# Tidying of names, semaphore lists and one scratch tile across the four sections of a raw Bass attention, MLP and fusion kernel

A Trainium2 kernel in raw Bass, reviewed for correctness before it was run.

## The reference

~~~python
import numpy as np
import jax
import jax.numpy as jnp
def _softmax(x, axis=-1):
    return jax.nn.softmax(x, axis=axis)
def _gelu(x):
    return jax.nn.gelu(x, approximate=True)
def _silu(x):
    return jax.nn.silu(x)
def _sigmoid(x):
    return jax.nn.sigmoid(x)
def _layernorm(x, axis=-1, eps=1e-05):
    m = jnp.mean(x, axis=axis, keepdims=True)
    v = jnp.var(x, axis=axis, keepdims=True)
    return (x - m) / jnp.sqrt(v + eps)
def _scatter_add(tgt, idx, src, axis=0):
    return tgt.at[idx].add(src)
def _segment_sum(src, seg, n):
    return jax.ops.segment_sum(src, seg, n)
kernel_name = 'mk_xattn_seq_d2_seqx_r8_a9d9ee'
def setup_inputs(seed: int=0):
    np.random.seed(seed)
    _w = jnp.asarray
    def _rec_inputs():
        import jax
        import jax.numpy as jnp
        _rk = jax.random.key(seed)
        x = 7.22e-05 + 1 * jax.random.normal(jax.random.fold_in(_rk, 1), (8, 256, 256), jnp.float32)
        _lenS = 256 - jax.random.randint(jax.random.fold_in(_rk, 7), (8,), 0, max(1, 256 // 4) + 1, jnp.int32)
        _lenS2 = 1601 - jax.random.randint(jax.random.fold_in(_rk, 8), (8,), 0, max(1, 1601 // 4) + 1, jnp.int32)
        _ctx_1024P = jax.random.normal(jax.random.fold_in(_rk, 11), (8, 16, 128), jnp.float32)
        _ctx_1024c = jax.random.dirichlet(jax.random.fold_in(_rk, 511), 0.3 * jnp.ones((16,), jnp.float32), (8, 1601))
        _ctx_1024t = jnp.einsum('bsk,bkd->bsd', _ctx_1024c, _ctx_1024P)
        _ctx_1024t = _ctx_1024t * jax.lax.rsqrt(jnp.mean(jnp.square(_ctx_1024t)) + 1e-12) * 0.953939
        ctx_1024 = -0.000514642 + 1.00011 * (_ctx_1024t + 0.3 * jax.random.normal(jax.random.fold_in(_rk, 611), (8, 1601, 128), jnp.float32))
        pos_1xS = jnp.broadcast_to(jnp.arange(256, dtype=jnp.int32), (1, 256))
        _validS = jnp.arange(256)[None, :] < _lenS[:, None]
        _validS2 = jnp.arange(1601)[None, :] < _lenS2[:, None]
        _causal = jnp.tril(jnp.ones((256, 256), dtype=bool))
        mask_BxS_ik0 = jnp.where(jnp.broadcast_to(_validS[:, :], (8, 256)), 0, 1).astype(jnp.int32)
        return (x, ctx_1024, pos_1xS, mask_BxS_ik0)
    x, ctx_1024, pos_1xS, mask_BxS_ik0 = _rec_inputs()
    def _L0_xattn_setup():
        import jax, jax.numpy as jnp
        import numpy as np
        H = 256
        NH = 16
        HD = H // NH
        CH = 128
        CC = 128
        CHD = CC // NH
        I = 688
        B = 2
        L = 256
        LE = 128
        EPS = 1e-06
        def rms_norm(x, w):
            xf = x.astype(jnp.float32)
            var = jnp.mean(xf * xf, axis=-1, keepdims=True)
            return (w * (xf * jax.lax.rsqrt(var + EPS))).astype(x.dtype)
        def expert_mask(tt):
            vm = jnp.zeros(tt.shape, dtype=bool)
            vm = vm.at[:, :-1].set((tt[:, :-1] == 1) & (tt[:, 1:] == 1))
            return vm
        def rotate_half(x):
            d = x.shape[-1] // 2
            return jnp.concatenate([-x[..., d:], x[..., :d]], axis=-1)
        def apply_rotary(q, k, position_ids, seq_len):
            inv = 1.0 / 10000.0 ** (jnp.arange(0, HD, 2, dtype=jnp.float32) / HD)
            t = jnp.arange(seq_len, dtype=jnp.float32)
            freqs = jnp.outer(t, inv)
            emb = jnp.concatenate([freqs, freqs], axis=-1)
            cos = jnp.cos(emb)[position_ids][:, None].astype(q.dtype)
            sin = jnp.sin(emb)[position_ids][:, None].astype(q.dtype)
            return (q * cos + rotate_half(q) * sin, k * cos + rotate_half(k) * sin)
        def sdpa(q, k, v, causal):
            scale = 1.0 / np.sqrt(q.shape[-1])
            scores = jnp.einsum('bhqd,bhkd->bhqk', q * scale, k)
            if causal:
                mask = jnp.tril(jnp.ones((q.shape[-2], k.shape[-2]), dtype=bool))
                scores = jnp.where(mask, scores, jnp.finfo(jnp.float32).min)
            p = jax.nn.softmax(scores.astype(jnp.float32), axis=-1).astype(q.dtype)
            return jnp.einsum('bhqk,bhkd->bhqd', p, v)
        def heads(x, nh, hd):
            b, l, _ = x.shape
            return x.reshape(b, l, nh, hd).transpose(0, 2, 1, 3)
        key = jax.random.key(seed)
        ks = jax.random.split(key, 20)
        s = 0.02
        f32 = jnp.float32
        return {'hidden_states': jax.random.normal(ks[0], (B, L, H), f32), 'encoder_outputs': jax.random.normal(ks[1], (B, LE, CH), f32), 'token_type_ids': jax.random.randint(ks[2], (B, L), 0, 2, jnp.int32), 'position_ids': jnp.arange(L, dtype=jnp.int32)[None, :], 'ln_in_w': jnp.ones((H,), f32), 'ln_post_attn_w': jnp.ones((H,), f32), 'ln_post_cross_w': jnp.ones((H,), f32), 'v_qkv': jax.random.normal(ks[3], (H, 3 * H), f32) * s, 'l_qkv': jax.random.normal(ks[4], (H, 3 * H), f32) * s, 'v_dense': jax.random.normal(ks[5], (H, H), f32) * s, 'l_dense': jax.random.normal(ks[6], (H, H), f32) * s, 'cq_w': jax.random.normal(ks[7], (H, CC), f32) * s, 'ckv_w': jax.random.normal(ks[8], (CH, 2 * CC), f32) * s, 'cdense_w': jax.random.normal(ks[9], (CC, H), f32) * s, 'v_gate': jax.random.normal(ks[10], (H, I), f32) * s, 'v_up': jax.random.normal(ks[11], (H, I), f32) * s, 'v_down': jax.random.normal(ks[12], (I, H), f32) * s, 'l_gate': jax.random.normal(ks[13], (H, I), f32) * s, 'l_up': jax.random.normal(ks[14], (H, I), f32) * s, 'l_down': jax.random.normal(ks[15], (I, H), f32) * s}
    _L0_xattn_all = _L0_xattn_setup()
    _L0_xattn_in = {k: v for k, v in _L0_xattn_all.items() if k in ('ln_in_w', 'ln_post_attn_w', 'ln_post_cross_w', 'v_qkv', 'l_qkv', 'v_dense', 'l_dense', 'cq_w', 'ckv_w', 'cdense_w', 'v_gate', 'v_up', 'v_down', 'l_gate', 'l_up', 'l_down')}
    del _L0_xattn_all
    def _L1_xattn_setup():
        import jax, jax.numpy as jnp
        import numpy as np
        EPS = 1e-06
        def _rmsnorm(x, w):
            var = jnp.mean(jnp.square(x), axis=-1, keepdims=True)
            return x * jax.lax.rsqrt(var + EPS) * w
        key = jax.random.key(seed)
        ks = jax.random.split(key, 6)
        B, N, M = (4, 512, 256)
        d_model, memory_dim = (256, 128)
        hidden_states = jax.random.normal(ks[0], (B, N, d_model), dtype=jnp.float32)
        memory = jax.random.normal(ks[1], (B, M, memory_dim), dtype=jnp.float32)
        W_mem = jax.random.normal(ks[2], (d_model, memory_dim), dtype=jnp.float32) / np.sqrt(memory_dim)
        W_gate = jax.random.normal(ks[3], (d_model, 2 * d_model), dtype=jnp.float32) / np.sqrt(2 * d_model)
        b_gate = jax.random.normal(ks[4], (d_model,), dtype=jnp.float32) * 0.01
        norm_w = jnp.ones((d_model,), dtype=jnp.float32)
        return {'hidden_states': hidden_states, 'memory': memory, 'W_mem': W_mem, 'W_gate': W_gate, 'b_gate': b_gate, 'norm_w': norm_w}
    _L1_xattn_all = _L1_xattn_setup()
    _L1_xattn_in = {k: v for k, v in _L1_xattn_all.items() if k in ('W_mem', 'W_gate', 'b_gate', 'norm_w')}
    del _L1_xattn_all
    return {'x': x, 'ctx_1024': ctx_1024, 'pos_1xS': pos_1xS, 'mask_BxS_ik0': mask_BxS_ik0, 'L0_xattn_ln_in_w': _L0_xattn_in['ln_in_w'], 'L0_xattn_ln_post_attn_w': _L0_xattn_in['ln_post_attn_w'], 'L0_xattn_ln_post_cross_w': _L0_xattn_in['ln_post_cross_w'], 'L0_xattn_v_qkv': _L0_xattn_in['v_qkv'], 'L0_xattn_l_qkv': _L0_xattn_in['l_qkv'], 'L0_xattn_v_dense': _L0_xattn_in['v_dense'], 'L0_xattn_l_dense': _L0_xattn_in['l_dense'], 'L0_xattn_cq_w': _L0_xattn_in['cq_w'], 'L0_xattn_ckv_w': _L0_xattn_in['ckv_w'], 'L0_xattn_cdense_w': _L0_xattn_in['cdense_w'], 'L0_xattn_v_gate': _L0_xattn_in['v_gate'], 'L0_xattn_v_up': _L0_xattn_in['v_up'], 'L0_xattn_v_down': _L0_xattn_in['v_down'], 'L0_xattn_l_gate': _L0_xattn_in['l_gate'], 'L0_xattn_l_up': _L0_xattn_in['l_up'], 'L0_xattn_l_down': _L0_xattn_in['l_down'], 'L1_xattn_W_mem': _L1_xattn_in['W_mem'], 'L1_xattn_W_gate': _L1_xattn_in['W_gate'], 'L1_xattn_b_gate': _L1_xattn_in['b_gate'], 'L1_xattn_norm_w': _L1_xattn_in['norm_w']}
def reference(x, ctx_1024, pos_1xS, mask_BxS_ik0, L0_xattn_ln_in_w, L0_xattn_ln_post_attn_w, L0_xattn_ln_post_cross_w, L0_xattn_v_qkv, L0_xattn_l_qkv, L0_xattn_v_dense, L0_xattn_l_dense, L0_xattn_cq_w, L0_xattn_ckv_w, L0_xattn_cdense_w, L0_xattn_v_gate, L0_xattn_v_up, L0_xattn_v_down, L0_xattn_l_gate, L0_xattn_l_up, L0_xattn_l_down, L1_xattn_W_mem, L1_xattn_W_gate, L1_xattn_b_gate, L1_xattn_norm_w):
    import jax
    import jax.numpy as jnp
    def _L0_xattn_ref(hidden_states, encoder_outputs, token_type_ids, position_ids, ln_in_w, ln_post_attn_w, ln_post_cross_w, v_qkv, l_qkv, v_dense, l_dense, cq_w, ckv_w, cdense_w, v_gate, v_up, v_down, l_gate, l_up, l_down):
        import jax, jax.numpy as jnp
        import numpy as np
        H = 256
        NH = 16
        HD = H // NH
        CH = 128
        CC = 128
        CHD = CC // NH
        I = 688
        B = 2
        L = 256
        LE = 128
        EPS = 1e-06
        def rms_norm(x, w):
            xf = x.astype(jnp.float32)
            var = jnp.mean(xf * xf, axis=-1, keepdims=True)
            return (w * (xf * jax.lax.rsqrt(var + EPS))).astype(x.dtype)
        def expert_mask(tt):
            vm = jnp.zeros(tt.shape, dtype=bool)
            vm = vm.at[:, :-1].set((tt[:, :-1] == 1) & (tt[:, 1:] == 1))
            return vm
        def rotate_half(x):
            d = x.shape[-1] // 2
            return jnp.concatenate([-x[..., d:], x[..., :d]], axis=-1)
        def apply_rotary(q, k, position_ids, seq_len):
            inv = 1.0 / 10000.0 ** (jnp.arange(0, HD, 2, dtype=jnp.float32) / HD)
            t = jnp.arange(seq_len, dtype=jnp.float32)
            freqs = jnp.outer(t, inv)
            emb = jnp.concatenate([freqs, freqs], axis=-1)
            cos = jnp.cos(emb)[position_ids][:, None].astype(q.dtype)
            sin = jnp.sin(emb)[position_ids][:, None].astype(q.dtype)
            return (q * cos + rotate_half(q) * sin, k * cos + rotate_half(k) * sin)
        def sdpa(q, k, v, causal):
            scale = 1.0 / np.sqrt(q.shape[-1])
            scores = jnp.einsum('bhqd,bhkd->bhqk', q * scale, k)
            if causal:
                mask = jnp.tril(jnp.ones((q.shape[-2], k.shape[-2]), dtype=bool))
                scores = jnp.where(mask, scores, jnp.finfo(jnp.float32).min)
            p = jax.nn.softmax(scores.astype(jnp.float32), axis=-1).astype(q.dtype)
            return jnp.einsum('bhqk,bhkd->bhqd', p, v)
        def heads(x, nh, hd):
            b, l, _ = x.shape
            return x.reshape(b, l, nh, hd).transpose(0, 2, 1, 3)
        b, l, _ = hidden_states.shape
        vm = expert_mask(token_type_ids)[..., None]
        residual = hidden_states
        x = rms_norm(hidden_states, ln_in_w)
        mixed = jnp.where(vm, x @ v_qkv, x @ l_qkv)
        q, k, v = jnp.split(mixed, 3, axis=-1)
        q, k, v = (heads(q, NH, HD), heads(k, NH, HD), heads(v, NH, HD))
        q, k = apply_rotary(q, k, position_ids, l)
        ctx = sdpa(q, k, v, causal=True)
        ctx = ctx.transpose(0, 2, 1, 3).reshape(b, l, H)
        attn_out = jnp.where(vm, ctx @ v_dense, ctx @ l_dense)
        hidden_states = residual + attn_out
        ci = rms_norm(hidden_states, ln_post_cross_w)
        cq = heads(ci @ cq_w, NH, CHD)
        ckv = encoder_outputs @ ckv_w
        ck, cv = jnp.split(ckv, 2, axis=-1)
        ck, cv = (heads(ck, NH, CHD), heads(cv, NH, CHD))
        cctx = sdpa(cq, ck, cv, causal=False)
        cctx = cctx.transpose(0, 2, 1, 3).reshape(b, l, CC)
        hidden_states = hidden_states + cctx @ cdense_w
        mi = rms_norm(hidden_states, ln_post_attn_w)
        v_out = jax.nn.silu(mi @ v_gate) * (mi @ v_up) @ v_down
        l_out = jax.nn.silu(mi @ l_gate) * (mi @ l_up) @ l_down
        hidden_states = hidden_states + jnp.where(vm, v_out, l_out)
        return hidden_states
    def _L1_xattn_ref(hidden_states, memory, W_mem, W_gate, b_gate, norm_w):
        import jax, jax.numpy as jnp
        import numpy as np
        EPS = 1e-06
        def _rmsnorm(x, w):
            var = jnp.mean(jnp.square(x), axis=-1, keepdims=True)
            return x * jax.lax.rsqrt(var + EPS) * w
        D = hidden_states.shape[-1]
        memory_proj = jnp.einsum('bme,de->bmd', memory, W_mem)
        scores = jnp.einsum('bnd,bmd->bnm', hidden_states, memory_proj) / jnp.sqrt(jnp.float32(D))
        attn = jax.nn.softmax(scores, axis=-1)
        memory_context = jnp.einsum('bnm,bmd->bnd', attn, memory_proj)
        gate_input = jnp.concatenate([hidden_states, memory_context], axis=-1)
        gate = jax.nn.sigmoid(jnp.einsum('bnf,df->bnd', gate_input, W_gate) + b_gate)
        fused = hidden_states + gate * memory_context
        return _rmsnorm(fused, norm_w)
    x = _L0_xattn_ref(x, ctx_1024, mask_BxS_ik0, pos_1xS, L0_xattn_ln_in_w, L0_xattn_ln_post_attn_w, L0_xattn_ln_post_cross_w, L0_xattn_v_qkv, L0_xattn_l_qkv, L0_xattn_v_dense, L0_xattn_l_dense, L0_xattn_cq_w, L0_xattn_ckv_w, L0_xattn_cdense_w, L0_xattn_v_gate, L0_xattn_v_up, L0_xattn_v_down, L0_xattn_l_gate, L0_xattn_l_up, L0_xattn_l_down)
    x = _L1_xattn_ref(x, ctx_1024, L1_xattn_W_mem, L1_xattn_W_gate, L1_xattn_b_gate, L1_xattn_norm_w)
    return x
_drawn_inputs = setup_inputs
def setup_inputs(seed=0):
    import zlib
    import numpy as np
    out = dict(_drawn_inputs(seed))
    spreads = {'L0_xattn_ln_in_w': (1.0, 0.6),
     'L0_xattn_ln_post_attn_w': (1.0, 0.6),
     'L0_xattn_ln_post_cross_w': (1.0, 0.6),
     'L1_xattn_norm_w': (1.0, 0.2)}
    factors = {'L0_xattn_v_qkv': 8.0,
     'L0_xattn_l_qkv': 3.588,
     'L0_xattn_v_dense': 8.0,
     'L0_xattn_l_dense': 3.66,
     'L0_xattn_cq_w': 64.0,
     'L0_xattn_v_gate': 5.334,
     'L0_xattn_v_up': 5.25,
     'L0_xattn_v_down': 5.265,
     'L1_xattn_b_gate': 64.0,
     'L0_xattn_ckv_w': 3.067,
     'L0_xattn_cdense_w': 3.096}
    for name, (base, spread) in spreads.items():
        noise = np.random.default_rng([zlib.crc32(name.encode()), seed]).standard_normal(out[name].shape)
        drawn = base * np.exp(spread * noise) if base else spread * noise
        out[name] = jnp.asarray(drawn.astype(out[name].dtype))
    for name, factor in factors.items():
        out[name] = (out[name] * factor).astype(out[name].dtype)
    return out
~~~

## The kernel before

This version passed the check below.

Parts that the change does not touch are left out, as marked.

~~~python
from collections import namedtuple
from contextlib import ExitStack
import numpy as np
import concourse.bass as bass
from concourse import mybir
ALU = mybir.AluOpType
ACT = mybir.ActivationFunctionType
F32 = mybir.dt.float32
F32R = mybir.dt.float32r
BF16 = mybir.dt.bfloat16
I32 = mybir.dt.int32
AX_X = mybir.AxisListType.X
P = 128
B, L, H = 8, 256, 256
LE, CH = 1601, 128
NH = 16
HD, CHD = H // NH, CH // NH
FF = 688
EPS = 1e-6
T = L // P
C = H // P
KT = (LE + P - 1) // P
LAST = LE - (KT - 1) * P
NJ = (KT + 3) // 4
EVEN = LAST + LAST % 2
MASKED = -(2.0 ** 120)
# ... lines 27 to 33 left out
NCONST = CM0 + 2 * P
# ... lines 35 to 65 left out
def allocator(nc, ctx):
    def sb(name, shape, dt=F32):
        return ctx.enter_context(nc.sbuf_tensor(name, shape, dt))
    def ps(name, shape, dt=F32):
        return ctx.enter_context(nc.psum_tensor(name, shape, dt))
    return sb, ps
def semaphores(nc, ctx, *names):
    return namedtuple("Semaphores", names)(*[ctx.enter_context(nc.semaphore(name)) for name in names])
# ... lines 74 to 81 left out
MAXIMA = [(0, 4 * i, 4) for i in range(4)] + [(1, 2 * i, 2) for i in range(8)]
# ... lines 83 to 110 left out
                put("norm", 0, False)
        if attend and k == NH // 4:
            put("context", 0, False)
    if attend:
        put("context", 1, False)
    if front:
        put("values", 1)
    if ahead:
        for e in range(2):
            put("inputs", e)
    if attend:
        for t in range(T):
            put("out", t)
    return out, slots
PLAN1 = {k: plan1(*k) for k in ((1, 0, 0), (1, 1, 0), (1, 1, 1), (0, 1, 1), (0, 0, 1))}
Turn = namedtuple("Turn", "number parity")
def iterations1(eng, one):
    first = 0
    per = PLAN1[1, 1, 1][1]
    assert per % RING1 == 0
    def run(pair, s, parts, slot0, bank0):
        one(Turn(2 * pair + (s + 2), s), Turn(2 * pair + (s + 1), 1 - s), Turn(2 * pair + s, s), parts, slot0, bank0)
    for s, parts in enumerate(((1, 0, 0), (1, 1, 0))):
        run(-1, s, parts, first, first % RING1)
        first += PLAN1[parts][1]
    with eng.Fori(0, B // 2 - 1) as pair:
        for s in range(2):
            run(pair, s, (1, 1, 1), (2 * per) * pair + (first + per * s), first % RING1)
    first += per * (B - 2)
    for s, parts in enumerate(((0, 1, 1), (0, 0, 1))):
        run(B // 2 - 1, s, parts, first, first % RING1)
        first += PLAN1[parts][1]
def self_attention(nc, g, io):
    with ExitStack() as ctx:
        sb, ps = allocator(nc, ctx)
        ident16 = sb("ident16", [P, P], BF16)
        causal = sb("causal", [P, 2 * P], BF16)
# ... lines 148 to 171 left out
        qkh = sb("qkt_hi", [P, 4, L], F32R)
        qkl = sb("qkt_lo", [P, 4, L], F32R)
        vs = [sb(f"v_self_{s}", [P, T, NH // 2, 64]) for s in range(2)]
        qm = [sb(f"q_rows1_{s}", [P, NH, L], F32R) for s in range(2)]
        ks = [sb(f"k_rows1_{s}", [P, NH // 2, L], F32R) for s in range(2)]
        mx = sb("max1", [P, T, NH])
        mn = sb("neg_max1", [P, T, P], F32R)
        pr = sb("probs1", [P, 2, 8, 384])
        rden = sb("rden1", [P, 256])
        cx = sb("ctx1", [P, C, L])
        cxh = sb("ctx_hi1", [P, C, L], F32R)
        cxl = sb("ctx_lo1", [P, C, L], F32R)
        stage = pr[:, :, :, :].rearrange("p a b n -> p (a b n)")
        staged = [stage[:, i * C * 3 * H:(i + 1) * C * 3 * H].rearrange("p (c n) -> p c n", c=C) for i in range(2)]
        staged_d = [stage[:, (6 + i) * C * H:(7 + i) * C * H].rearrange("p (c n) -> p c n", c=C) for i in range(2)]
        m = semaphores(nc, ctx, "wq_loaded", "wd_loaded", "w1_hi", "w1_lo", "in_loaded", "next_loaded", "table_ready",
                       "pos_f", "picks", "cs_psum", "v_zero", "v_ones", "rows_init", "x_loaded", "work_ready", "work_free",
                       "ssq_ready", "var_ready", "rstd_ready", "rex_ready", "xe_ready", "xh_ready", "xl_ready",
                       "rot_parts", "rot_ready", "qkh_ready", "qkl_ready", "v_ready", "q_rows_ready", "k_rows_ready", "k_rows_begun", "mh_ready",
                       "ml_ready", "max_rows_part", "st_ready", "exp_done", "nd_ready", "rden_ready", "ctx_ready",
                       "cxh_ready", "cxl_ready", "res_v", "const_ready", "vm_ready")
        ident = g.const[:, ID0:ID0 + P]
        Q_ROWS, K_ROWS = 24 * 16, 12 * 16
        block = ctx.enter_context(nc.Block())
        @block.sync
        def _(sp):
            sp.dma_start(g.const[:, :], io["const"]).then_inc(m.in_loaded, 16)
            sp.dma_start(lnw[:, :], io["L0_xattn_ln_in_w"].rearrange("(c p) -> p c", p=P),
                         allow_slow_non_contiguous=True).then_inc(m.in_loaded, 16)
            for i, name in enumerate(("L0_xattn_v_qkv", "L0_xattn_l_qkv")):
                sp.dma_start(staged[i], io[name].rearrange("(c p) n -> p c n", p=P)).then_inc(m.wq_loaded, 16)
            sp.dma_start(posr[:, :], io["pos_1xS"].broadcast_to([P, L])).then_inc(m.in_loaded, 16)
            tt = io["mask_BxS_ik0"].rearrange("b (t p) -> p b t", p=P)
            sp.dma_start(g.tok[:, :].rearrange("p (b t) -> p b t", t=T), tt, allow_slow_non_contiguous=True).then_inc(m.in_loaded, 16)
            sp.wait_ge(m.const_ready, 1)
            nxt = io["mask_BxS_ik0"][:, 1:L]
            dst = g.tok_next[:, :].rearrange("p (b t) -> p b t", t=T)
            sp.dma_start(dst[:, :, 0], nxt[:, 0:P].rearrange("b p -> p b"), allow_slow_non_contiguous=True).then_inc(m.in_loaded, 16)
            sp.dma_start(dst[0:P - 1, :, 1], nxt[:, P:L - 1].rearrange("b p -> p b"), allow_slow_non_contiguous=True).then_inc(m.in_loaded, 16)
            for i, name in enumerate(("L0_xattn_v_dense", "L0_xattn_l_dense")):
                sp.dma_start(staged_d[i], io[name].rearrange("(c p) n -> p c n", p=P)).then_inc(m.wd_loaded, 16)
            def one(g2, f, b, parts, slot0, bank0):
                if not parts[1]:
                    return
                sp.wait_ge(m.qkl_ready, 2 * f.number + 1)
                qv = qm[f.parity][:, :, :].rearrange("p (a r e) n -> p a r e n", a=2, e=2).bitcast(F32)
                for blk, part in enumerate((qkh, qkh, qkl)):
                    for r in range(4):
                        for e in range(2):
                            to, src = 32 * blk + 16 * e, 32 * r + 16 * e
                            sp.dma_start(qv[to:to + 16, :, r, e, :],
                                         part[src:src + 16, 0:2, :].bitcast(F32)).then_inc(m.q_rows_ready, 16)
            iterations1(sp, one)
        @block.gpsimd
        def _(pool):
            pool.dma_start(g.x[:, 0:T, :], io["x"][0].rearrange("(t p) n -> p t n", p=P)).then_inc(m.x_loaded, 16)
            pool.dma_start(g.x[:, T:B * T, :], io["x"][1:B].rearrange("b (t p) n -> p (b t) n", p=P)).then_inc(m.x_loaded, 16)
            for s in range(2):
                nc.gpsimd.memset(vs[s][:, :, :, :], 0.0).then_inc(m.v_zero, 1)
            nc.gpsimd.memset(vones[:, :, :], 0.0).then_inc(m.v_zero, 1)
            pool.wait_ge(m.v_zero, 3)
            nc.gpsimd.memset(vones[:, 0, 0:16], 1.0).then_inc(m.v_ones, 1)
            nc.gpsimd.memset(vones[:, 1, 16:32], 1.0).then_inc(m.v_ones, 1)
            pool.wait_ge(m.const_ready, 5)
            def one(g2, f, b, parts, slot0, bank0):
                for what, k, slot in PLAN1[parts][0]:
                    if what == "norm":
                        pool.wait_ge(m.ssq_ready, 2 * g2.number + 2)
                        nc.gpsimd.tensor_tensor(var[:, :], ssq[:, :], g.eps[:, :], ALU.add).then_inc(m.var_ready, 1)
                        pool.wait_ge(m.var_ready, g2.number + 1)
# ... lines 242 to 540 left out
QUADS = NH // 4
ITEMS = 26
CHUNKS = 13
FRONT = 14
QC = NJ - 1
HOLD, LATE = 4, 2
# ... lines 547 to 599 left out
PLAN = {k: plan(*k) for k in ((1, 0, 0), (1, 1, 0), (1, 1, 1), (0, 1, 1), (0, 0, 1))}
# ... lines 601 to 618 left out
def cross_attention(nc, g, io):
    with ExitStack() as ctx:
# ... lines 621 to 645 left out
        kh = sb("ckt_hi", [P, LE], F32R)
        kl = sb("ckt_lo", [P, LE], F32R)
        vraw = enc
        va = [sb(f"v_cross_{s}", [P, KT, NH // 2, 2, 18]) for s in range(2)]
        mp = sb("max_parts2", [P, T, NH, NJ])
        mx = sb("max2", [P, T, NH])
        mn = sb("neg_max2", [P, T, P], F32R)
        mt = sb("neg_max_rows2", [P, L])
        pr = sb("probs2", [P, 4, 4, 256])
        stage = pr[:, 0:2, 0, :]
        accs = sb("acc_sb2", [P, QUADS, 2, 256])
        rden = sb("rden2", [P, L])
        cx = sb("ctx2", [P, L])
        cxh = sb("ctx_hi2", [P, L], F32R)
        cxl = sb("ctx_lo2", [P, L], F32R)
        m = semaphores(nc, ctx, "w2_loaded", "w2_hi", "w2_lo", "v_zeroed", "v_one", "rows_zero", "key_ones", "acc_zero", "work_ready", "work_free",
              "ssq_ready", "eps_added", "rstd_ready", "xs_ready", "xh_ready", "xl_ready", "qh_ready", "qb_ready",
              "qm_ready", "enc_loaded", "eh_ready", "kh_ready", "ks_ready00", "ks_ready01", "ks_ready02", "ks_ready03",
              "ks_ready10", "ks_ready11", "ks_ready12", "ks_ready13", "va_ready", "mx_ready", "mh_ready", "ml_ready",
              "mrow_ready", "st_ready", "exp_done", "pv_done", "acc_copied", "acc_used", "rden_ready", "cxh_ready",
              "cxl_ready")
        ks_ready = [[m.ks_ready00, m.ks_ready01, m.ks_ready02, m.ks_ready03],
                    [m.ks_ready10, m.ks_ready11, m.ks_ready12, m.ks_ready13]]
        ident = g.const[:, ID0:ID0 + P]
        NS = QUADS * CHUNKS
        DMA = 16
        def chunk(k):
            quad, r = divmod(k, CHUNKS)
            return quad, (4 * quad + r // QC if r < CHUNKS - 1 else None), r % QC
        def item(k):
            pair, r = divmod(k, ITEMS // 2)
            if r == ITEMS // 2 - 1:
                return pair // 2, 2 * pair, None, NJ - 1
            return pair // 2, 2 * pair + r // (T * QC), (r // QC) % T, r % QC
        def front_part(k):
            return ("x", 0) if k == 0 else ("q", 0) if k == 1 else (("t", "k", "v")[(k - 2) % 3], (k - 2) // 3)
# ... lines 682 to 685 left out
        def _(sp):
            sp.dma_start(lnw[:, :], io["L0_xattn_ln_post_cross_w"].rearrange("(c p) -> p c", p=P),
                         allow_slow_non_contiguous=True).then_inc(m.w2_loaded, DMA)
            sp.dma_start(stage[:, :, 0:CH], io["L0_xattn_cq_w"].rearrange("(c p) n -> p c n", p=P)).then_inc(m.w2_loaded, DMA)
            sp.dma_start(stage[:, 0, CH:2 * CH], io["L0_xattn_ckv_w"][:, 0:CH]).then_inc(m.w2_loaded, DMA)
            sp.dma_start(stage[:, 1, CH:2 * CH], io["L0_xattn_ckv_w"][:, CH:2 * CH]).then_inc(m.w2_loaded, DMA)
            sp.dma_start(cx[:, :], io["L0_xattn_cdense_w"]).then_inc(m.w2_loaded, DMA)
            def one(f, n, b, parts, slot0, bank0):
                if not parts[0]:
                    return
                i, s = f.number, f.parity
                if parts != (1, 0, 0):
                    sp.wait_ge(m.va_ready, 4 * i)
                load_encoder(i)
                sp.wait_ge(m.work_free, slot0 + (slot_of(parts, "front", 1) + 4))
                if parts != (1, 0, 0):
                    sp.wait_ge(m.qm_ready, 4 * i)
                for blk, part in enumerate((qh, qh, ql)):
                    for quad in range(QUADS):
                        sp.dma_start(qb[32 * blk:32 * blk + 32, quad, :].bitcast(F32),
                                     part[32 * quad:32 * quad + 32, :].bitcast(F32)).then_inc(m.qb_ready, DMA)
                sp.wait_ge(m.work_free, slot0 + (slot_of(parts, "front", FRONT - 2) + 4))
                for quad in range(QUADS):
                    if parts[2]:
                        sp.wait_ge(m.exp_done, NS * b.number + (CHUNKS * (quad + 1) + 2))
                    for blk, part in enumerate((kh, kl, kh)):
                        sp.dma_start(ks[s][32 * blk:32 * blk + 32, quad, :].bitcast(F32),
# ... lines 713 to 780 left out
        def _(act):
# ... lines 782 to 784 left out
            def one(f, n, b, parts, slot0, bank0):
                if parts[0]:
                    for t in range(T):
                        nc.scalar.activation(xs[:, t, :], g.x[:, 2 * f.number + t, :], ACT.Square, scale=H ** -0.5,
                                             accum_out=ssq[:, t:t + 1]).then_inc(m.ssq_ready, 1)
                for what, k, slot in PLAN[parts][0]:
                    if what == "scores":
                        act.wait_ge(m.st_ready, NS * b.number + (k + 1))
                        act.wait_ge(m.pv_done, NS * b.number + (k + 1))
                        rows = P if chunk(k)[1] is not None else LAST
                        nc.scalar.activation(pr[0:rows, k % 4], st[0:rows, k % 2], ACT.Exp,
                                             scale=CHD ** -0.5).then_inc(m.exp_done, 1)
                    elif what == "values" and k % CHUNKS == CHUNKS - 1:
                        if k == CHUNKS - 1:
                            act.wait_ge(m.acc_used, b.number + 1)
                        act.wait_ge(m.pv_done, NS * b.number + (k + 5))
                        nc.scalar.activation(accs[:, k // CHUNKS, :, :], acc[:, :, :], ACT.Copy).then_inc(m.acc_copied, 1)
                    elif what == "front":
                        front(f, parts, *front_part(k), work[:, (bank0 + slot) % 3, :], slot0 + (slot + 1))
                    elif what == "sums" and k == 1:
                        act.wait_ge(m.work_free, slot0 + (slot + 4))
                        nc.scalar.activation(cxh[:, :], cx[:, :], ACT.Copy).then_inc(m.cxh_ready, 1)
            def front(f, parts, kind, j, src, ready):
                if kind == "v":
# ... lines 809 to 811 left out
                if kind == "x":
                    for c in range(C):
                        nc.scalar.activation(xh[:, c, :], src[:, c * L:(c + 1) * L], ACT.Copy,
                                             scale=lnw[:, c:c + 1]).then_inc(m.xh_ready, 1)
                elif kind == "q":
                    nc.scalar.activation(qh[:, :], src[:, 0:L], ACT.Copy).then_inc(m.qh_ready, 2)
                elif kind == "t":
                    nc.scalar.activation(eh[:, j % 2, 0:w], src[:, 0:w], ACT.Copy).then_inc(m.eh_ready, 1)
                else:
                    if j == 0 and parts != (1, 0, 0):
                        for quad in range(QUADS):
                            before = f.before if f.parity else f.before - 1
                            act.wait_ge(ks_ready[1 - f.parity][quad], 3 * DMA * (before + 1))
                    nc.scalar.activation(kh[:, 512 * j:512 * j + w], src[:, 0:w], ACT.Copy).then_inc(m.kh_ready, 1)
            iterations(act, one)
        @block.vector
        def _(dve):
            nc.vector.tensor_copy(mn[:, :, :], g.zero[:, 0:1].unsqueeze(2).broadcast_to([P, T, P])).then_inc(m.rows_zero, 1)
            nc.vector.memset(acc[:, :, :], 0.0).then_inc(m.acc_zero, 1)
            dve.wait_ge(m.w2_loaded, 5 * DMA)
            pieces = ((wq_hi[:, :, :], wq_lo[:, :, :], stage[:, :, 0:CH]), (wkv_hi[:, 0:CH], wkv_lo[:, 0:CH], stage[:, 0, CH:2 * CH]),
                      (wkv_hi[:, CH:2 * CH], wkv_lo[:, CH:2 * CH], stage[:, 1, CH:2 * CH]), (wd_hi[:, :], wd_lo[:, :], cx[:, :]))
            for hi, lo, src in pieces:
                split_hi(nc, hi, src).then_inc(m.w2_hi, 1)
            dve.wait_ge(m.w2_hi, 4)
            for hi, lo, src in pieces:
                split_lo(nc, lo, src, hi).then_inc(m.w2_lo, 1)
            dve.wait_ge(m.rows_zero, 1)
            dve.wait_ge(m.w2_lo, 4)
            dve.sem_inc(m.work_free, 3)
            def one(f, n, b, parts, slot0, bank0):
                for what, k, slot in PLAN[parts][0]:
                    if what == "norm":
                        dve.wait_ge(m.rstd_ready, f.number + 1)
                        for t in range(T):
                            nc.vector.tensor_scalar(xs[:, t, :], g.x[:, 2 * f.number + t, :], rstd[:, t:t + 1], None,
                                                    ALU.mult).then_inc(m.xs_ready, 1)
                    if slot is not None:
                        src = work[:, (bank0 + slot) % 3, :]
                    if what == "max":
                        quad, h, t, j = item(k)
                        dve.wait_ge(m.work_ready, slot0 + (slot + 1))
                        if t is None:
# ... lines 855 to 861 left out
                    elif what in ("maxcol", "lastcol"):
                        of = n if what == "maxcol" else b
                        dve.wait_ge(m.work_ready, slot0 + (slot + 1))
                        if not (parts == (1, 1, 0) and k == 0):
                            dve.wait_ge(m.mrow_ready, 4 * of.number + k)
                        nc.vector.tensor_copy(mt[96:128, :], src[96:128, 0:L]).then_inc(m.work_free, 1)
                    elif what == "front":
# ... lines 869 to 876 left out
                    elif what == "out":
                        if k == 0:
                            dve.wait_ge(m.cxh_ready, b.number + 1)
                            split_lo(nc, cxl[:, :], cx[:, :], cxh[:, :]).then_inc(m.cxl_ready, 1)
                        dve.wait_ge(m.work_ready, slot0 + (slot + 1))
                        xt = g.x[:, 2 * b.number + k, :]
# ... lines 883 to 885 left out
                if parts == (1, 0, 0):
                    for rows in ks:
                        nc.vector.tensor_copy(rows[96:128, :, :],
                                              g.one[96:128, 0:1].unsqueeze(2).broadcast_to([32, QUADS, LE])).then_inc(m.key_ones, 1)
            def row_maxima(n, quad, slot0, last_slot):
                hs = slice(4 * quad, 4 * quad + 4)
                dve.wait_ge(m.work_free, slot0 + (last_slot + 4))
                nc.vector.reduce_max(mx[:, :, hs], mp[:, :, hs, :], AX_X).then_inc(m.mx_ready, 1)
                dve.wait_ge(m.mx_ready, 4 * n.number + (quad + 1))
                nc.vector.tensor_scalar(mn[:, :, 96 + 4 * quad:100 + 4 * quad], mx[:, :, hs], -1.0, None,
                                        ALU.mult).then_inc(m.mh_ready, 1)
                dve.wait_ge(m.mh_ready, 4 * n.number + (quad + 1))
                nc.vector.scalar_tensor_tensor(mn[:, :, 112 + 4 * quad:116 + 4 * quad], mx[:, :, hs], -1.0,
                                               mn[:, :, 96 + 4 * quad:100 + 4 * quad].bitcast(F32), ALU.mult,
                                               ALU.subtract).then_inc(m.ml_ready, 1)
            def front(f, n, parts, kind, j, src, ready):
                w = chunk_cols(j)
                if kind == "x":
                    dve.wait_ge(m.xh_ready, 2 * f.number + 2)
                    for c in range(C):
                        ins = nc.vector.scalar_tensor_tensor(xl[:, c, :], src[:, c * L:(c + 1) * L], lnw[:, c:c + 1],
                                                             xh[:, c, :].bitcast(F32), ALU.mult, ALU.subtract)
                        ins.then_inc(m.xl_ready if c == 0 else m.work_free, 1)
                elif kind == "q":
                    dve.wait_ge(m.qh_ready, 2 * f.number + 2)
                    nc.vector.tensor_tensor(ql[:, :], src[:, 0:L], qh[:, :].bitcast(F32), ALU.subtract).then_inc(m.work_free, 1)
                elif kind == "t":
                    dve.wait_ge(m.eh_ready, 4 * f.number + (j + 1))
                    nc.vector.tensor_tensor(el[:, j % 2, 0:w], src[:, 0:w], eh[:, j % 2, 0:w].bitcast(F32),
                                            ALU.subtract).then_inc(m.work_free, 1)
                elif kind == "k":
                    dve.wait_ge(m.kh_ready, 4 * f.number + (j + 1))
                    nc.vector.tensor_tensor(kl[:, 512 * j:512 * j + w], src[:, 0:w], kh[:, 512 * j:512 * j + w].bitcast(F32),
                                            ALU.subtract).then_inc(m.work_free, 1)
                else:
                    dve.wait_ge(m.work_ready, ready)
                    tiles = chunk_tiles(j)
                    rows = tile_rows(tiles[-1])
                    nc.vector.tensor_copy(vraw[0:rows, tiles[0]:tiles[-1] + 1, :],
                                          src[0:rows, 0:len(tiles) * CH].rearrange("p (k c) -> p k c", c=CH)).then_inc(m.work_free, 1)
            iterations(dve, one)
        @block.tensor
        def _(pe):
            pe.sem_inc(m.pv_done, 4)
            pe.sem_inc(m.acc_used, 1)
            pe.wait_ge(m.w2_lo, 4)
            pe.wait_ge(m.rows_zero, 1)
            pe.wait_ge(m.acc_zero, 1)
            pe.wait_ge(m.v_one, 4)
            def one(f, n, b, parts, slot0, bank0):
                for what, k, slot in PLAN[parts][0]:
                    if slot is not None:
                        dst = work[:, (bank0 + slot) % 3, :]
                        if what not in ("sums", "out", "maxcol", "lastcol") and what != "front":
                            pe.wait_ge(m.work_free, slot0 + (slot + 1))
                    if what == "max":
                        maxima(n, k, dst)
                    elif what in ("maxcol", "lastcol"):
                        pe.wait_ge(m.ml_ready, 4 * (n if what == "maxcol" else b).number + (k + 1))
                        pe.wait_ge(m.work_free, slot0 + (slot + 1))
                        for t in range(T):
                            last = nc.tensor.transpose(dst[:, t * P:(t + 1) * P], mn[:, t, :].bitcast(F32), ident)
# ... lines 948 to 955 left out
                    elif what == "sums":
                        if k == 0:
                            pe.wait_ge(m.acc_copied, 4 * b.number + 5)
                        pe.wait_ge(m.work_free, slot0 + (slot + 1))
                        for par in range(2):
# ... lines 961 to 969 left out
                    elif what == "out":
                        if k == 0:
                            pe.wait_ge(m.cxl_ready, b.number + 1)
                        pe.wait_ge(m.work_free, slot0 + (slot + 1))
                        terms = three(((cxh[:, k * P:(k + 1) * P], cxl[:, k * P:(k + 1) * P]), (wd_hi[:, :], wd_lo[:, :])))
# ... lines 975 to 1059 left out
FT = 6
FW = (FF + FT - 1) // FT
# ... lines 1062 to 1065 left out
def mlp(nc, g, io, loads, fw):
    with ExitStack() as ctx:
# ... lines 1068 to 1074 left out
        d_lo = sb("w_down_lo", [P, FT, 2 * H], F32R)
        lnw = sb("ln_mlp_w", [P, C])
        sq = sb("squares3", [P, T, H])
        ssq = sb("mean_squares3", [P, T])
        var = sb("variance3", [P, T])
        rstd = sb("rstd3", [P, T])
        rex = sb("rstd_by_expert3", [P, 2, T])
        xe = sb("x_by_expert3", [P, 2, T, H])
        xh = sb("xt_hi3", [P, 2, C, L], F32R)
        xl = sb("xt_lo3", [P, 2, C, L], F32R)
        th = sb("tanh3", [P, 2, L])
        sg = sb("gated3", [P, 2, L])
        pa = sb("act3", [P, FT, L])
        ah = sb("act_hi3", [P, FT, L], F32R)
        al = sb("act_lo3", [P, FT, L], F32R)
        m = semaphores(nc, ctx, "ln_loaded", "gu_loaded", "d_loaded", "gu_hi_ready", "gu_hi_act", "gu_lo_ready", "d_hi_ready", "d_lo_ready", "ssq_ready",
              "eps_added", "rstd_ready", "rex_ready", "xe_ready", "xh_ready", "xl_ready", "work_ready", "work_free",
              "th_ready", "sg_ready", "ah_ready", "al_ready", "res_v")
        ident = g.const[:, ID0:ID0 + P]
        FIRST = 2
        PIECES = [(slice(0, FW), slice(0, FT - 1)), (slice(0, ff_width(FT - 1)), slice(FT - 1, FT))]
        block = ctx.enter_context(nc.Block())
        width = ff_width
        def iterations(eng, one):
            with eng.Fori(0, B - 1) as b:
                one(b, True)
            one(B - 1, False)
        def slot(b, n):
            return SLOTS3 * b + (FIRST + n)
        def out_slot(t, ahead):
            return FT + (2 if ahead else 0) + t
        @block.sync
        def _(sp):
            sp.dma_start(lnw[:, :], io["L0_xattn_ln_post_attn_w"].rearrange("(c p) -> p c", p=P),
                         allow_slow_non_contiguous=True).then_inc(m.ln_loaded, 16)
            for e, x in enumerate("vl"):
                for u, name in enumerate(("gate", "up")):
                    sp.dma_start(raw_gu[:, e, u], io[f"L0_xattn_{x}_{name}"].rearrange("(c p) n -> p c n", p=P)).then_inc(m.gu_loaded, 16)
            for e, x in enumerate("vl"):
                wd = io[f"L0_xattn_{x}_down"]
                sp.dma_start(raw_d[0:FW, 0:FT - 1, e * H:(e + 1) * H],
                             wd[0:FW * (FT - 1), :].rearrange("(k p) n -> p k n", p=FW)).then_inc(m.d_loaded, 16)
                sp.dma_start(raw_d[0:width(FT - 1), FT - 1, e * H:(e + 1) * H], wd[FW * (FT - 1):FF, :]).then_inc(m.d_loaded, 16)
            sp.dma_start(fw.w_gate[:, :, :], io["L1_xattn_W_gate"].rearrange("(c p) n -> p c n", p=P)).then_inc(loads.w4, 16)
            sp.dma_start(fw.w_mem[:, :, :], io["L1_xattn_W_mem"].rearrange("(c p) n -> p c n", p=P)).then_inc(loads.w4, 16)
            sp.dma_start(fw.b_gate[:, :], io["L1_xattn_b_gate"].rearrange("(a n) -> a n", a=1).broadcast_to([P, H])).then_inc(loads.w4, 16)
            sp.dma_start(fw.norm_w[:, :], io["L1_xattn_norm_w"].rearrange("(a n) -> a n", a=1).broadcast_to([P, H])).then_inc(loads.w4, 16)
            rows = io["ctx_1024"][0]
            sp.dma_start(fw.enc0[:, 0:KT - 1, :], rows[0:(KT - 1) * P, :].rearrange("(k p) c -> p k c", p=P)).then_inc(loads.enc0, 16)
            sp.dma_start(fw.enc0[0:LAST, KT - 1, :], rows[(KT - 1) * P:LE, :]).then_inc(loads.enc0, 16)
        @block.gpsimd
        def _(pool):
            def norm(b):
                pool.wait_ge(m.ssq_ready, 2 * b + 2)
                nc.gpsimd.tensor_tensor(var[:, :], ssq[:, :], g.eps[:, :], ALU.add).then_inc(m.eps_added, 1)
                pool.wait_ge(m.eps_added, b + 1)
                nc.gpsimd.tensor_tensor(rstd[:, :], var[:, :], g.minus_half[:, :], ALU.pow).then_inc(m.rstd_ready, 1)
            norm(0)
            with pool.Fori(1, B) as b:
# ... lines 1134 to 1342 left out
def fusion(nc, g, io, loads, fw):
    with ExitStack() as ctx:
# ... lines 1345 to 1357 left out
        enc = [fw.enc0, sb("memory_1", [P, KT, CH])]
        xh = [sb(f"xt_hi4_{s}", [P, C, L], F32R) for s in range(2)]
        xl = [sb(f"xt_lo4_{s}", [P, C, L], F32R) for s in range(2)]
        qh = [sb(f"queries_hi_{s}", [P, L], F32R) for s in range(2)]
        ql = [sb(f"queries_lo_{s}", [P, L], F32R) for s in range(2)]
        eh = sb("memory_t_hi", [P, LE + 1], F32R)
        el = sb("memory_t_lo", [P, LE + 1], F32R)
        mp = sb("max_parts4", [P, T, NJ])
        mx = sb("max4", [P, T])
        nm = sb("neg_max4", [P, T])
        pr = sb("probs4", [P, T, LE])
        sums = sb("prob_sum_parts4", [P, T, NJ])
        total = sb("prob_sums4", [P, T])
        rt = sb("reciprocal_sums4", [P, T])
        pt = sb("probs_t4", [P, KT, L])
        tt = sb("memory_mix", [P, L])
        tth = sb("memory_mix_hi", [P, L], F32R)
        ttl = sb("memory_mix_lo", [P, L], F32R)
        cv = [sb(f"context_{s}", [P, T, H]) for s in range(2)]
        gp = sb("gate_part", [P, T, H])
        gs = [sb(f"gate_in_{s}", [P, T, H]) for s in range(2)]
        th = sb("tanh4", [P, T, H])
        fz = sb("gated_context", [P, T, H])
        fu = sb("fused", [P, T, H])
        sq = sb("squares4", [P, T, H])
        ssq = sb("mean_squares4", [P, T])
        var = sb("variance4", [P, T])
        rstd = sb("rstd4", [P, T])
        y = [sb(f"y_{s}", [P, T, H]) for s in range(2)]
        m = semaphores(nc, ctx, "pad_ready", "xc_ready", "gt_psum", "gt_ready", "m_psum", "mt_ready", "fold_ready", "w4_hi", "w4_lo", "enc_free", "xh_ready", "qh_ready", "eh_ready", "work_ready", "work_free", "st_ready",
              "mp_ready", "mx_ready", "nm_ready", "exp_done", "total_ready", "rt_ready", "tth_ready", "cv_ready", "gp_ready", "th_ready",
              "fz_ready", "fu_ready", "ssq_ready", "eps_added", "rstd_ready", "y_ready", "y_free", "stored")
        enc_loaded = [loads.enc0, loads.enc1]
        ident = g.const[:, ID0:ID0 + P]
        block = ctx.enter_context(nc.Block())
        def slot_of(parts, what, k):
            return next(s for w, n, s in PLAN4[parts][0] if (w, n) == (what, k))
        @block.sync
        def _(sp):
            def one(f, n, b, parts, slot0, bank0):
                if parts[0] and parts != (1, 0, 0):
                    if parts[2]:
                        sp.wait_ge(m.enc_free, 2 * f.number - 2)
                    src = io["ctx_1024"]
                    rows = src[f.number] if isinstance(f.number, int) else src[bass.ds(f.number, 1)].rearrange("a l c -> (a l) c")
                    dst, sem = enc[f.parity], enc_loaded[f.parity]
                    sp.dma_start(dst[:, 0:KT - 1, :], rows[0:(KT - 1) * P, :].rearrange("(k p) c -> p k c", p=P)).then_inc(sem, 16)
                    sp.dma_start(dst[0:LAST, KT - 1, :], rows[(KT - 1) * P:LE, :]).then_inc(sem, 16)
                if parts[2]:
                    sp.wait_ge(m.y_ready, 2 * b.number + 2)
                    out = io["out"]
                    dst = out[b.number] if isinstance(b.number, int) else out[bass.ds(b.number, 1)].rearrange("a l c -> (a l) c")
                    sp.dma_start(dst.rearrange("(t p) n -> p t n", p=P), y[b.parity][:, :, :]).then_inc(m.stored, 16)
                    sp.wait_ge(m.stored, 16 * b.number + 16)
                    sp.sem_inc(m.y_free, 1)
            sp.sem_inc(m.y_free, 2)
            iterations4(sp, one)
        @block.gpsimd
        def _(pool):
            def one(f, n, b, parts, slot0, bank0):
                for what, k, slot in PLAN4[parts][0]:
                    if what == "x" and k == 0:
                        if parts[1]:
                            pool.wait_ge(m.xh_ready, 2 * f.number)
                        nc.gpsimd.tensor_copy(xc[:, :, :], g.x[:, bass.ds(2 * f.number, 2), :]).then_inc(m.xc_ready, 1)
                    elif what == "finish":
                        pool.wait_ge(m.ssq_ready, 2 * b.number + 2)
                        nc.gpsimd.tensor_tensor(var[:, :], ssq[:, :], g.eps[:, :], ALU.add).then_inc(m.eps_added, 1)
                        pool.wait_ge(m.eps_added, b.number + 1)
                        nc.gpsimd.tensor_tensor(rstd[:, :], var[:, :], g.minus_half[:, :], ALU.pow).then_inc(m.rstd_ready, 1)
            iterations4(pool, one)
        @block.scalar
# ... lines 1430 to 1663 left out
_INS = ["x", "ctx_1024", "pos_1xS", "mask_BxS_ik0", "L0_xattn_ln_in_w", "L0_xattn_ln_post_attn_w",
# ... lines 1665 to 1668 left out
def kernel(**inputs):
# ... lines 1670 to 1673 left out
    for name in _INS:
        a = np.ascontiguousarray(inputs[name])
        arrays[f"in_{name}"] = a
        io[name] = nc.dram_tensor(f"in_{name}", a.shape, mybir.dt.from_np(a.dtype), kind="ExternalInput").ap()
    arrays["in_constants"] = constants()
    io["const"] = nc.dram_tensor("in_constants", (P, NCONST), F32, kind="ExternalInput").ap()
    io["out"] = nc.dram_tensor("out_0", (B, L, H), F32, kind="ExternalOutput").ap()
# ... lines 1681 to 1684 left out
~~~

## The change

The change clears away names that no longer carry anything. The semaphores `next_loaded`, `rden_ready` (cross attention only), `fold_ready` and `gp_ready` go, as does the fusion tile `tt`. `rows_zero` becomes `mn_zero`, after the tile whose zeroing it reports, and the tuple `Turn` becomes `Numbered`. The remaining semaphore lists are wrapped to one width, and no instruction, wait value or trip count is meant to change.

~~~diff
--- before.py
+++ after.py
@@ -122,15 +122,15 @@
         for t in range(T):
             put("out", t)
     return out, slots
 PLAN1 = {k: plan1(*k) for k in ((1, 0, 0), (1, 1, 0), (1, 1, 1), (0, 1, 1), (0, 0, 1))}
-Turn = namedtuple("Turn", "number parity")
+Numbered = namedtuple("Numbered", "number parity")
 def iterations1(eng, one):
     first = 0
     per = PLAN1[1, 1, 1][1]
     assert per % RING1 == 0
     def run(pair, s, parts, slot0, bank0):
-        one(Turn(2 * pair + (s + 2), s), Turn(2 * pair + (s + 1), 1 - s), Turn(2 * pair + s, s), parts, slot0, bank0)
+        one(Numbered(2 * pair + (s + 2), s), Numbered(2 * pair + (s + 1), 1 - s), Numbered(2 * pair + s, s), parts, slot0, bank0)
     for s, parts in enumerate(((1, 0, 0), (1, 1, 0))):
         run(-1, s, parts, first, first % RING1)
         first += PLAN1[parts][1]
     with eng.Fori(0, B // 2 - 1) as pair:
@@ -183,14 +183,14 @@
         cxl = sb("ctx_lo1", [P, C, L], F32R)
         stage = pr[:, :, :, :].rearrange("p a b n -> p (a b n)")
         staged = [stage[:, i * C * 3 * H:(i + 1) * C * 3 * H].rearrange("p (c n) -> p c n", c=C) for i in range(2)]
         staged_d = [stage[:, (6 + i) * C * H:(7 + i) * C * H].rearrange("p (c n) -> p c n", c=C) for i in range(2)]
-        m = semaphores(nc, ctx, "wq_loaded", "wd_loaded", "w1_hi", "w1_lo", "in_loaded", "next_loaded", "table_ready",
-                       "pos_f", "picks", "cs_psum", "v_zero", "v_ones", "rows_init", "x_loaded", "work_ready", "work_free",
+        m = semaphores(nc, ctx, "wq_loaded", "wd_loaded", "w1_hi", "w1_lo", "in_loaded", "table_ready", "pos_f",
+                       "picks", "cs_psum", "v_zero", "v_ones", "rows_init", "x_loaded", "work_ready", "work_free",
                        "ssq_ready", "var_ready", "rstd_ready", "rex_ready", "xe_ready", "xh_ready", "xl_ready",
-                       "rot_parts", "rot_ready", "qkh_ready", "qkl_ready", "v_ready", "q_rows_ready", "k_rows_ready", "k_rows_begun", "mh_ready",
-                       "ml_ready", "max_rows_part", "st_ready", "exp_done", "nd_ready", "rden_ready", "ctx_ready",
-                       "cxh_ready", "cxl_ready", "res_v", "const_ready", "vm_ready")
+                       "rot_parts", "rot_ready", "qkh_ready", "qkl_ready", "v_ready", "q_rows_ready", "k_rows_ready",
+                       "k_rows_begun", "mh_ready", "ml_ready", "max_rows_part", "st_ready", "exp_done", "nd_ready",
+                       "rden_ready", "ctx_ready", "cxh_ready", "cxl_ready", "res_v", "const_ready", "vm_ready")
         ident = g.const[:, ID0:ID0 + P]
         Q_ROWS, K_ROWS = 24 * 16, 12 * 16
         block = ctx.enter_context(nc.Block())
         @block.sync
@@ -657,14 +657,15 @@
         rden = sb("rden2", [P, L])
         cx = sb("ctx2", [P, L])
         cxh = sb("ctx_hi2", [P, L], F32R)
         cxl = sb("ctx_lo2", [P, L], F32R)
-        m = semaphores(nc, ctx, "w2_loaded", "w2_hi", "w2_lo", "v_zeroed", "v_one", "rows_zero", "key_ones", "acc_zero", "work_ready", "work_free",
-              "ssq_ready", "eps_added", "rstd_ready", "xs_ready", "xh_ready", "xl_ready", "qh_ready", "qb_ready",
-              "qm_ready", "enc_loaded", "eh_ready", "kh_ready", "ks_ready00", "ks_ready01", "ks_ready02", "ks_ready03",
-              "ks_ready10", "ks_ready11", "ks_ready12", "ks_ready13", "va_ready", "mx_ready", "mh_ready", "ml_ready",
-              "mrow_ready", "st_ready", "exp_done", "pv_done", "acc_copied", "acc_used", "rden_ready", "cxh_ready",
-              "cxl_ready")
+        m = semaphores(nc, ctx, "w2_loaded", "w2_hi", "w2_lo", "v_zeroed", "v_one", "mn_zero", "key_ones",
+                       "acc_zero", "work_ready", "work_free", "ssq_ready", "eps_added", "rstd_ready", "xs_ready",
+                       "xh_ready", "xl_ready", "qh_ready", "qb_ready", "qm_ready", "enc_loaded", "eh_ready",
+                       "kh_ready", "ks_ready00", "ks_ready01", "ks_ready02", "ks_ready03", "ks_ready10",
+                       "ks_ready11", "ks_ready12", "ks_ready13", "va_ready", "mx_ready", "mh_ready", "ml_ready",
+                       "mrow_ready", "st_ready", "exp_done", "pv_done", "acc_copied", "acc_used", "cxh_ready",
+                       "cxl_ready")
         ks_ready = [[m.ks_ready00, m.ks_ready01, m.ks_ready02, m.ks_ready03],
                     [m.ks_ready10, m.ks_ready11, m.ks_ready12, m.ks_ready13]]
         ident = g.const[:, ID0:ID0 + P]
         NS = QUADS * CHUNKS
@@ -825,9 +826,9 @@
                     nc.scalar.activation(kh[:, 512 * j:512 * j + w], src[:, 0:w], ACT.Copy).then_inc(m.kh_ready, 1)
             iterations(act, one)
         @block.vector
         def _(dve):
-            nc.vector.tensor_copy(mn[:, :, :], g.zero[:, 0:1].unsqueeze(2).broadcast_to([P, T, P])).then_inc(m.rows_zero, 1)
+            nc.vector.tensor_copy(mn[:, :, :], g.zero[:, 0:1].unsqueeze(2).broadcast_to([P, T, P])).then_inc(m.mn_zero, 1)
             nc.vector.memset(acc[:, :, :], 0.0).then_inc(m.acc_zero, 1)
             dve.wait_ge(m.w2_loaded, 5 * DMA)
             pieces = ((wq_hi[:, :, :], wq_lo[:, :, :], stage[:, :, 0:CH]), (wkv_hi[:, 0:CH], wkv_lo[:, 0:CH], stage[:, 0, CH:2 * CH]),
                       (wkv_hi[:, CH:2 * CH], wkv_lo[:, CH:2 * CH], stage[:, 1, CH:2 * CH]), (wd_hi[:, :], wd_lo[:, :], cx[:, :]))
@@ -835,9 +836,9 @@
                 split_hi(nc, hi, src).then_inc(m.w2_hi, 1)
             dve.wait_ge(m.w2_hi, 4)
             for hi, lo, src in pieces:
                 split_lo(nc, lo, src, hi).then_inc(m.w2_lo, 1)
-            dve.wait_ge(m.rows_zero, 1)
+            dve.wait_ge(m.mn_zero, 1)
             dve.wait_ge(m.w2_lo, 4)
             dve.sem_inc(m.work_free, 3)
             def one(f, n, b, parts, slot0, bank0):
                 for what, k, slot in PLAN[parts][0]:
@@ -928,9 +929,9 @@
         def _(pe):
             pe.sem_inc(m.pv_done, 4)
             pe.sem_inc(m.acc_used, 1)
             pe.wait_ge(m.w2_lo, 4)
-            pe.wait_ge(m.rows_zero, 1)
+            pe.wait_ge(m.mn_zero, 1)
             pe.wait_ge(m.acc_zero, 1)
             pe.wait_ge(m.v_one, 4)
             def one(f, n, b, parts, slot0, bank0):
                 for what, k, slot in PLAN[parts][0]:
@@ -1086,11 +1087,12 @@
         sg = sb("gated3", [P, 2, L])
         pa = sb("act3", [P, FT, L])
         ah = sb("act_hi3", [P, FT, L], F32R)
         al = sb("act_lo3", [P, FT, L], F32R)
-        m = semaphores(nc, ctx, "ln_loaded", "gu_loaded", "d_loaded", "gu_hi_ready", "gu_hi_act", "gu_lo_ready", "d_hi_ready", "d_lo_ready", "ssq_ready",
-              "eps_added", "rstd_ready", "rex_ready", "xe_ready", "xh_ready", "xl_ready", "work_ready", "work_free",
-              "th_ready", "sg_ready", "ah_ready", "al_ready", "res_v")
+        m = semaphores(nc, ctx, "ln_loaded", "gu_loaded", "d_loaded", "gu_hi_ready", "gu_hi_act", "gu_lo_ready",
+                       "d_hi_ready", "d_lo_ready", "ssq_ready", "eps_added", "rstd_ready", "rex_ready", "xe_ready",
+                       "xh_ready", "xl_ready", "work_ready", "work_free", "th_ready", "sg_ready", "ah_ready",
+                       "al_ready", "res_v")
         ident = g.const[:, ID0:ID0 + P]
         FIRST = 2
         PIECES = [(slice(0, FW), slice(0, FT - 1)), (slice(0, ff_width(FT - 1)), slice(FT - 1, FT))]
         block = ctx.enter_context(nc.Block())
@@ -1369,9 +1371,8 @@
         sums = sb("prob_sum_parts4", [P, T, NJ])
         total = sb("prob_sums4", [P, T])
         rt = sb("reciprocal_sums4", [P, T])
         pt = sb("probs_t4", [P, KT, L])
-        tt = sb("memory_mix", [P, L])
         tth = sb("memory_mix_hi", [P, L], F32R)
         ttl = sb("memory_mix_lo", [P, L], F32R)
         cv = [sb(f"context_{s}", [P, T, H]) for s in range(2)]
         gp = sb("gate_part", [P, T, H])
@@ -1383,11 +1384,13 @@
         ssq = sb("mean_squares4", [P, T])
         var = sb("variance4", [P, T])
         rstd = sb("rstd4", [P, T])
         y = [sb(f"y_{s}", [P, T, H]) for s in range(2)]
-        m = semaphores(nc, ctx, "pad_ready", "xc_ready", "gt_psum", "gt_ready", "m_psum", "mt_ready", "fold_ready", "w4_hi", "w4_lo", "enc_free", "xh_ready", "qh_ready", "eh_ready", "work_ready", "work_free", "st_ready",
-              "mp_ready", "mx_ready", "nm_ready", "exp_done", "total_ready", "rt_ready", "tth_ready", "cv_ready", "gp_ready", "th_ready",
-              "fz_ready", "fu_ready", "ssq_ready", "eps_added", "rstd_ready", "y_ready", "y_free", "stored")
+        m = semaphores(nc, ctx, "pad_ready", "xc_ready", "gt_psum", "gt_ready", "m_psum", "mt_ready", "w4_hi",
+                       "w4_lo", "enc_free", "xh_ready", "qh_ready", "eh_ready", "work_ready", "work_free",
+                       "st_ready", "mp_ready", "mx_ready", "nm_ready", "exp_done", "total_ready", "rt_ready",
+                       "tth_ready", "cv_ready", "th_ready", "fz_ready", "fu_ready", "ssq_ready", "eps_added",
+                       "rstd_ready", "y_ready", "y_free", "stored")
         enc_loaded = [loads.enc0, loads.enc1]
         ident = g.const[:, ID0:ID0 + P]
         block = ctx.enter_context(nc.Block())
         def slot_of(parts, what, k):
~~~

## The check

The check is the build for the chip, then a run in the instruction-level simulator with its race detector on. The run must end, and the outputs must be finite and agree with the reference within bounds. The ways it can end:

A. it passes
B. a data race: two accesses to the same memory (SBUF, PSUM or DRAM) that nothing orders, a PSUM bank conflict among them
C. a semaphore race: a wait that different increments can meet, or an increment or clear that is not ordered with a wait and can change what the wait sees
D. deadlock or hang: instructions wait on each other for ever, whether the build finds the cycle, the simulator stops, or the run times out
E. NaN or inf turns up in an output or on the way
F. wrong values: finite, but they differ from the reference by more than the check allows
G. a read of memory that was never written or still holds another tile's data, or an access out of bounds
H. the build refuses the kernel: no space, an operand or instruction that the hardware rules do not allow, or a check of the builder such as low-precision accumulation
I. the chip stops the program with an error

## The review, before the run

No engine instruction in the diff changes its operands, its order or its wait value. What can break is a name that something still uses, or a side effect of allocating fewer objects.

**Semaphore lists, compared name by name.**
- Self attention goes from 44 names to 43; only `next_loaded` is gone.
- Cross attention goes from 43 to 42; `rden_ready` is gone and `mn_zero` stands where `rows_zero` stood.
- The MLP has 22 before and after.
- Fusion goes from 34 to 32, without `fold_ready` and `gp_ready`.
- No name is doubled, merged by a missing comma or lost in the rewrapping. The eight `ks_ready` names that `ks_ready = [[...` looks up are all there.

**Could a removed semaphore still be used?** A leftover `m.x` would raise an attribute error during the build.
- `next_loaded`: both next-token DMAs, into `dst[:, :, 0]` and `dst[0:P - 1, :, 1]`, end in `.then_inc(m.in_loaded, 16)`. With the constants, norm weight, positions and tokens that is six DMAs, or 96 on `in_loaded`. A wait on `next_loaded` with no increment would have hung the version that passed.
- `rden_ready` in cross attention: the DVE branch for "sums" is not shown. The visible style is that the DVE instruction that drains a work bank increments `work_free`, which also serves as its completion signal. ScalarE reads `cx` after `act.wait_ge(m.work_free, slot0 + (slot + 4))`, and `row_maxima` orders the DVE against itself the same way. A reciprocal from a work bank would then need no semaphore of its own. Self attention keeps its own `rden_ready`.
- `gp_ready`, `fold_ready`: no visible line uses them. The `gp` tile itself stays, and its PSUM source would be released through `work_free` as elsewhere.
- `tt`: `tth` and `ttl` stay. The kernel's splits into high and low parts read PSUM directly elsewhere (`qh`, `ql` from `src`), so an unused staging tile is plausible.

**`mn_zero`.** The producer is the `tensor_copy` into `mn`, one increment, once. Both visible consumers, `dve.wait_ge(m.mn_zero, 1)` and `pe.wait_ge(m.mn_zero, 1)`, were renamed with it. In the visible code only DVE writes `mn` and only PE reads it, in `maxcol` and `lastcol`. PE still takes the same wait before its first turn, so ordering is unchanged.

**`Numbered`.** It has the same two fields, and all three constructor calls in `run` were renamed. Two dangers remain: a hidden use of `Turn`, and a later module-level `Numbered` with other fields, since `iterations1` resolves the name when called. Cross attention reads `f.before`, so its tuple has more fields and is a different type. If it were also called `Numbered`, the two-argument calls would fail in the build. Nothing shown says so. The old `Turn` cannot have been rebound to an incompatible tuple, because the earlier version passed.

**Allocation.** `tt` is `[P, L]` in fp32, 1 KiB per partition, so the fusion tiles allocated after it move by that much and SBUF use falls. The element alignment of fp32 tiles survives the move. Visible accesses go through named slices, so none depends on a neighbour's address. Semaphore indices may shift by up to four; the visible code names its semaphores and uses no index. The four lists total 139, well under the 256 per core that the Trainium skill's main page gives.

**Counts, banks, numerics.** `PLAN1`, the `first` and `per` arithmetic, the rings, the `work_free` seed of 3 and the `pv_done` seed of 4 are untouched. Trip by trip, every wait meets the same increments as before. Arithmetic is identical, so accuracy and finiteness carry over.

Least trust goes to the unseen lines that may still name `Turn`, `rows_zero`, `rden_ready`, `fold_ready`, `gp_ready` or `tt`, and to a possible second `Numbered`. The removals are section-specific, with `rden_ready` kept in one section and dropped in another, which points to a usage check per section.

Chances: A 0.90, B 0.01, C 0.01, D 0.01, E 0.003, F 0.005, G 0.007, H 0.05, I 0.005.

Forecast: A

## The result

The version passed the check.

## Which parts matter

Each of these was run through the same check:

- the change without its part at lines 1373 to 1389 (from `tt = sb("memory_mix", [P, L])`) of the kernel before: passed the check

## Why

The change holds because it alters names and allocations only. No printed instruction changes its operands, order, wait value or trip count, and the kernel before passed the same check.

**The renamed semaphore.** `mn_zero` is raised once, by the `tensor_copy` that zeroes `mn`. Both printed waits were renamed with it.
- `dve.wait_ge(m.mn_zero, 1)` orders the zeroing before the DVE's own later writes in `row_maxima`, such as `mn[:, :, 96 + 4 * quad:100 + 4 * quad]`.
- `pe.wait_ge(m.mn_zero, 1)` orders it before the transposes of `mn[:, t, :]`.

Had one wait kept `m.rows_zero`, the namedtuple would have had no such field and the build would have stopped. With only the PE wait dropped, the DVE wait and `ml_ready` would still put the zeroing before the transposes. Neither slip was run.

**The removed semaphores.** The lists go from 44 to 43 names, 43 to 42, 22 to 22, and 34 to 32. Only `next_loaded`, the cross-attention `rden_ready`, `fold_ready` and `gp_ready` go. Since `semaphores` builds a namedtuple, an executed use of a removed field fails in the build. The pass therefore shows that no executed line, printed or left out, still named one. For `next_loaded` the printed code agrees: both next-token DMAs end in `.then_inc(m.in_loaded, 16)`.

A different slip lay close by. Self attention and cross attention both had `rden_ready`, and only the second lost it. Deleting the name from the self-attention list would have broken the build if that section uses it; this was not run. A missing comma in the rewrapped strings would have joined two names and lost both. The comparison of the lists finds none.

**The renamed tuple.** `Numbered` keeps the fields `number parity`, and all three calls inside `run` in `iterations1` were renamed. That function looks the name up when it is called. A later module-level `Numbered` that required more fields would have made the two-argument calls fail in the build. The pass rules out a rebinding that refuses them; it does not show whether any other line binds the name.

**The removed tile.** `tt` was `[P, L]` in fp32, 256 × 4 bytes, or 1 KiB per partition. The high and low tiles `tth` and `ttl` stay. The full change passed without `tt`, so no executed line needed it.

**The run with a part left out.** It keeps lines 1373 to 1389 as they were, that is `tt` and the old fusion list with `fold_ready` and `gp_ready`. It passed as well. So the rest of the change does not depend on the fusion part, and the pass of the full change shows that this part does no harm. No part was run alone.

**Not settled.** The runs do not show which left-out lines order the cross-attention reciprocal or the gate part. They show only that those lines do not need the removed names.

## On a chip

No run on a chip is shown. By the printed code the change gives the chip the same instructions, with at most shifted semaphore numbers and fusion tile addresses, so what a chip run would still have to settle is what the kernel before left open. One such matter is the ScalarE `Exp`, which the Trainium skill's page "ScalarE: Activation LUTs" measures at up to 165 ULP from exact for inputs in [1,2); whether the simulator models that error is not shown.

## The review in hindsight

The forecast was right. The step that decided it was comparing the four semaphore lists name by name (44 to 43, 43 to 42, 22 to 22, 34 to 32) and then asking, for each missing name, whether a use could remain. The review also saw that such a use, or a clash over `Numbered`, would appear in the build, and gave H the largest share of the rest.

One statement is wrong in detail: "only DVE writes `mn` and only PE reads it". The printed `row_maxima` also reads `mn` on DVE, as the operand `mn[:, :, 96 + 4 * quad:100 + 4 * quad].bitcast(F32)` of its `scalar_tensor_tensor`. That read is ordered by `dve.wait_ge(m.mh_ready, 4 * n.number + (quad + 1))`, which the change leaves alone, so the conclusion stands.

The accounts of how the cross-attention reciprocal and the gate part do without their semaphores were inferences from the visible style. They were worded as such, and the runs do not confirm the mechanism.

## What to carry to other kernels

When a change removes or renames semaphores and tiles, compare the lists name by name and follow each lost name to its increments and waits, section by section, because the same name may live on in another section. When names are fields of a namedtuple, a leftover use in executed code stops the build, whereas a dropped wait would not, so count the waits separately from the names. For a renamed semaphore, check every engine that waits on it, the engine that raises it included.
